# A change to a kernel

A Trainium2 kernel in raw Bass. Each change is traced through the code before it is run; then its result is given, and at the end why.

## The inputs

From the reference program:

~~~python
kernel_name = 'mk_flamingo_gated_d1_seqx_r2_9d30e7'
~~~

The reference program's inputs, by name, type and shape:

~~~text
x: float32 [4, 1024, 1024]
ctx_512: float32 [4, 1024, 256]
g_xattn: float32 [1]
g_ffn: float32 [1]
L0_xattn_W: float32 [1, 512]
L0_xattn_b: float32 [1]
L0_ffn_wg: float32 [1024, 8]
L0_ffn_W: float32 [8, 1024, 1024]
L0_ffn_b: float32 [8, 1024]
~~~

## The kernel

This version passes the check below. Parts that the changes do not touch are left out, as marked.

~~~python
from contextlib import ExitStack
import numpy as np
import concourse.bass as bass
from concourse import mybir
P = 128
F32 = mybir.dt.float32
F32R = mybir.dt.float32r
BF16 = mybir.dt.bfloat16
U32 = mybir.dt.uint32
I32 = mybir.dt.int32
ALU = mybir.AluOpType
ACT = mybir.ActivationFunctionType
AX = mybir.AxisListType
MIX = 0.6
EPS = 1e-5
def build(nc, x, ctx, g_xattn, g_ffn, mix_w, mix_b, wg, W, bias, out):
    B, S, H = x.shape
    D = ctx.shape[2]
    E = W.shape[0]
    N = B * S
    T = N // P
    K = H // P
    DC = D // P
    TB = S // P
    GR = 4
    NG = T // GR
    assert (K, TB, DC, E) == (8, 8, 2, 8) and T % GR == 0
    ROW = H + 16
    TOK, SQ, TH, MEAN, VAR, LG = H, H + 1, H + 2, H + 3, H + 4, H + 8
    RX = 16
    RTH = 4
    LEAD = 6
    Q, NB, QW = 4, 4, H // 4
    RING = 3
    TURN = 2 * RING
    SLOTS = -(-(2 * (E - 1) + N // P) // TURN) * TURN
    TAB = SLOTS + TURN
    HALVES = 2 * E
    HALF = H // 2
    NOBODY = 2 * N
    WR = 4
    x_t = x.rearrange("b (p c) h -> b c p h", c=TB)
    ctx_t = ctx.rearrange("b (p a c) d -> b a p (c d)", a=TB // GR, c=GR)
    out_rows = out.rearrange("b s h -> (b s) h")
    table = nc.dram_tensor("table", [E * N, ROW], F32, kind="Internal").ap()
    sj_row = nc.dram_tensor("sj_row", [B, S], F32, kind="Internal").ap()
    SCORED_BEHIND = {0: (2, 0, 2), 1: (2, 2, 4), 2: (3, 0, 2), 3: (3, 2, 4)}
    for g in range(4, NG):
        SCORED_BEHIND.update({2 * g - 2: (g, 0, 2), 2 * g - 1: (g, 2, 4)})
    st = ExitStack()
    with st:
        def sb(name, shape, dt=F32, where=st):
            return where.enter_context(nc.sbuf_tensor(name, shape, dt))
        def sem(name):
            return st.enter_context(nc.semaphore(name))
        ident = sb("ident", [P, P])
        eight_ones = sb("eight_ones", [P, E])
        ones_bf = sb("ones_bf", [P, P], BF16)
        lower_bf = sb("lower_bf", [P, P], BF16)
        gates = sb("gates", [P, 3])
        th2 = sb("th2", [P, 2])
        c2 = sb("c2", [P, 1])
        c_ln = sb("c_ln", [P, 1])
        nc_ln = sb("nc_ln", [P, 1])
        nc2h = sb("nc2h", [P, 1])
        c2h = sb("c2h", [P, 1])
        minus_half = sb("minus_half", [P, GR])
        minus_one = sb("minus_one", [P, 1])
        wcol = sb("wcol", [P, 2 * DC])
        wj_bc = sb("wj_bc", [P, DC, P])
        wg_sb = sb("wg_sb", [P, K, E])
        si_half = sb("si_half", [P, T])
        sj_col = sb("sj_col", [P, T])
        raw = sb("raw", [P, 2, 2, 6])
        ln_v = sb("ln_v", [P, GR])
        ln_r = sb("ln_r", [P, GR])
        ln_a = sb("ln_a", [P, T])
        ln_na = sb("ln_na", [P, GR])
        ln_ma = sb("ln_ma", [P, T])
        ln_b = sb("ln_b", [P, T])
        iota_pick = sb("iota_pick", [P, E])
        ebase = sb("ebase", [P, E])
        iota_slot = sb("iota_slot", [P, TAB])
        iota_p = sb("iota_p", [P, 1])
        cum0_f = sb("cum0_f", [P, E])
        cum = sb("cum", [P, 2, E], BF16)
        top = sb("top", [P, GR])
        pick = sb("pick", [P, GR, E])
        top_pick = sb("top_pick", [P, GR])
        onehot = sb("onehot", [P, 2, GR, E], BF16)
        hot_sum = sb("hot_sum", [P, E])
        place = sb("place", [P, GR, E])
        pos = sb("pos", [P, T], U32)
        cnt = sb("cnt", [P, E], I32)
        n_slots_i = sb("n_slots_i", [P, E], I32)
        n_slots = sb("n_slots", [P, E])
        slot_end = sb("slot_end", [P, E])
        slot_start = sb("slot_start", [P, E])
        total = sb("total", [P, E])
        row = sb("row", [P, TAB])
        row_f = sb("row_f", [P, TAB])
        limit = sb("limit", [P, TAB])
        slot_tab = sb("slot_tab", [P, 4, TAB], I32)
        in_place = sb("in_place", [P, 2], I32)
        n_filled = sb("n_filled", [P, 1], I32)
        beyond = sb("beyond", [P, TAB])
        scal = sb("scal", [P, RING, 8])
        ez = sb("ez", [P, E])
        scatter_row = sb("scatter_row", [P, RING], U32)
        bias_bc = sb("bias_bc", [P, 2, H])
        w_raw = sb("w_raw", [P, WR, NB, QW])
        zone = ExitStack()
        with zone:
            even_weights = sb("even_weights", [P, 2, K, H], F32, zone)
            xr = sb("xr", [P, RX, ROW], F32, zone)
            th = sb("th", [P, RTH, H], F32, zone)
            ctx_in = sb("ctx_in", [P, 2, GR * D], F32, zone)
            ctx_tr = sb("ctx_tr", [P, GR, DC, P], F32, zone)
            sj = sb("sj", [P, 2, P, TB], F32, zone)
            xc_tr = sb("xc_tr", [P, 2, K, P], F32, zone)
            zone_end = nc.sbuf_base
        w_row = even_weights[:, 0, 0, 0:2 * D]
        all_products = even_weights[:, :, :, :].rearrange("p a k o -> p (a k o)")[:, 2 * D:]
        lower_f, ones = th[:, RTH - 1, 0:P], th[:, RTH - 2, 0:P]
        after_start, start_by_slot = [ctx_tr[:, :, :, :].rearrange("p c d n -> p (c d n)")[:, TAB * E * j:TAB * E * (j + 1)]
                                      .rearrange("p (s e) -> p s e", e=E) for j in range(2)]
        sj_flat = sj[:, 0, :, :].rearrange("p n c -> p (n c)")
        end_by_slot = sj_flat[:, 0:TAB * E].rearrange("p (s e) -> p s e", e=E)
        n_begun, newest, nth, base, not_last, used, kinds = [
            sj_flat[:, TAB * (E + j):TAB * (E + j + 1)] for j in range(7)]
        wt = sb("wt", [P, 4, 2, K, HALF], F32R)
        rows = sb("rows", [P, RING, ROW])
        xb = sb("xb", [P, 2, NB, QW])
        xt = sb("xt", [P, RING, 2, K, P], F32R)
        rb = sb("rb", [P, H])
        if zone_end > nc.sbuf_base:
            sb("gap", [P, (zone_end - nc.sbuf_base) // 4])
        pair = [st.enter_context(nc.psum_tensor(f"pair{i}", [P, 2 * HALF], F32)) for i in range(4)]
        xt_ps, out_ps = pair[0:2], pair[0:2]
        cut_a, cut_b = pair[2], pair[3]
        lgt_ps, small = pair[3][0:E, 0:HALF].rearrange("e (r n) -> e r n", r=GR), pair[3][:, HALF:2 * HALF]
        lg_ps = small[:, 0:GR * E].rearrange("p (r e) -> p r e", e=E)
        rank_ps = small[:, 64:64 + GR * E].rearrange("p (r e) -> p r e", e=E)
        tot_ps = pair[3][:, 0:E]
        lgt = bias_bc[0:E, 1, 0:HALF].rearrange("e (r n) -> e r n", r=GR)
        gates_landed = sem("gates_landed")
        wcol_landed = sem("wcol_landed")
        w_row_landed = sem("w_row_landed")
        wg_landed = sem("wg_landed")
        bias_landed = sem("bias_landed")
        x_landed = [sem(f"x_landed{s}") for s in range(RX)]
        ctx_landed = [sem(f"ctx_landed{s}") for s in range(2)]
        row_stored = [sem(f"row_stored{s}") for s in range(RX)]
        w_landed = [sem(f"w_landed{s}") for s in range(WR)]
        xb_landed = [sem(f"xb_landed{s}") for s in range(2)]
        rows_landed = [sem(f"rows_landed{s}") for s in range(2)]
        out_stored = [sem(f"out_stored{s}") for s in range(2)]
        pool_step = sem("pool_step")
        dve_step = sem("dve_step")
        pool_passed = sem("pool_passed")
        dve_passed = sem("dve_passed")
        act_passed = sem("act_passed")
        ones_ready = sem("ones_ready")
        masks_ready = sem("masks_ready")
        tanh_ready = sem("tanh_ready")
        scales_ready = sem("scales_ready")
        wj_ready = sem("wj_ready")
        ctx_turned = sem("ctx_turned")
        ctx_copied = sem("ctx_copied")
        sj_summed = sem("sj_summed")
        sj_col_ready = sem("sj_col_ready")
        sj_stored = sem("sj_stored")
        sj_landed = sem("sj_landed")
        ln_b_ready = sem("ln_b_ready")
        sj_ready = sem("sj_ready")
        si_ready = sem("si_ready")
        raw_ready = sem("raw_ready")
        mv_ready = sem("mv_ready")
        tok_ready = sem("tok_ready")
        th_ready = sem("th_ready")
        lin_ready = sem("lin_ready")
        xc_ready = sem("xc_ready")
        sq_ready = sem("sq_ready")
        xc_turned = sem("xc_turned")
        xc_copied = sem("xc_copied")
        routed = sem("routed")
        lgt_copied = sem("lgt_copied")
        by_token = sem("by_token")
        hot_ready = sem("hot_ready")
        ranked = sem("ranked")
        pos_ready = sem("pos_ready")
        cum_ready = sem("cum_ready")
        totalled = sem("totalled")
        slots_told = sem("slots_told")
        limits_told = sem("limits_told")
        w_turned = sem("w_turned")
        w_hi_ready = sem("w_hi_ready")
        w_ready = sem("w_ready")
        xb_turned = sem("xb_turned")
        xt_hi_ready = sem("xt_hi_ready")
        xt_ready = sem("xt_ready")
        var_ready = sem("var_ready")
        rstd_ready = sem("rstd_ready")
        esum_ready = sem("esum_ready")
        rec_ready = sem("rec_ready")
        mean_part = sem("mean_part")
        gate_part = sem("gate_part")
        gate_ready = sem("gate_ready")
        rb_ready = sem("rb_ready")
        base_ready = sem("base_ready")
        summed = sem("summed")
        finished = sem("finished")
        block = st.enter_context(nc.Block())
        def ctx_home(g):
            return pair[(2, 0)[g]]
        def ctx_turned_home(g):
            return xc_tr[:, 1, :, :].rearrange("p (c d) n -> p c d n", c=GR) if g else ctx_tr[:, :, :, :]
        def sj_sum(g):
            return ctx_home(g)[:, 0:HALF].rearrange("p (c n) -> p c n", c=GR)
        def slot_of(t):
            return t % RX
        def tile_of(rows_of, t):
            return rows_of[t // TB, t % TB]
        def group_of(rows_of, g):
            return rows_of[g // 2, g % 2]
        def in_blocks(rows_of, q):
            return rows_of[:, QW * q:QW * (q + 1)].rearrange("(b i) c -> i b c", b=NB)
        def blocked(tile):
            return tile.rearrange("p b (k j) -> p k b j", j=32)
        def turned(ps):
            return ps[:, :].rearrange("p (k b i) -> p k b i", k=K, b=NB)
        def load_blocks(engine, row0, u):
            for q in (0, 2, 1, 3):
                engine.dma_start(xb[32 * q:32 * (q + 1), u % 2, :, :],
                                 in_blocks(table[bass.ds(row0, P), :], q)).then_inc(xb_landed[u % 2], 16)
        def load_rows(engine, row0, u, place):
            engine.dma_start(rows[:, bass.ds(place, 1), :].rearrange("p a h -> p (a h)"),
                             table[bass.ds(row0, P), :]).then_inc(rows_landed[u % 2], 16)
        @block.sync
        def _(sp):
            for g in range(2):
                sp.dma_start(ctx_in[:, g, :], group_of(ctx_t, g)).then_inc(ctx_landed[g], 16)
            for t in range(4):
                sp.dma_start(xr[:, t, 0:H], tile_of(x_t, t)).then_inc(x_landed[t], 16)
            def load_context(g):
                if g < 4:
                    sp.wait_ge(ctx_turned, g - 1)
                sp.wait_ge(si_ready, g - 1)
                sp.dma_start(ctx_in[:, g % 2, :], group_of(ctx_t, g)).then_inc(ctx_landed[g % 2], 16)
            def spread_scores(b):
                sp.wait_ge(sj_col_ready, 2 * b)
                sp.dma_start(sj_row[b:b + 1, :].rearrange("a (p c) -> (a p) c", c=TB),
                             sj_col[:, TB * b:TB * (b + 1)]).then_inc(sj_stored, 16)
                sp.wait_ge(sj_stored, 16 * b)
                if b > 1:
                    sp.wait_ge(th_ready, TB * (b - 1))
                sp.dma_start(sj[:, b % 2, :, :].rearrange("p n c -> p (n c)"),
                             sj_row[b:b + 1, :].to_broadcast([P, S])).then_inc(sj_landed, 16)
            sp.dma_start(wg_sb[:, :, :], wg.rearrange("(k p) e -> p k e", p=P)).then_inc(wg_landed, 16)
            for t in range(4, 6):
                sp.dma_start(xr[:, t, 0:H], tile_of(x_t, t)).then_inc(x_landed[t], 16)
            for g in (2, 3):
                load_context(g)
            for t in range(6, 12):
                sp.dma_start(xr[:, t, 0:H], tile_of(x_t, t)).then_inc(x_landed[t], 16)
            load_context(4)
            for t in range(12, RX):
                sp.dma_start(xr[:, t, 0:H], tile_of(x_t, t)).then_inc(x_landed[t], 16)
            spread_scores(1)
            load_context(5)
            sp.dma_start(bias_bc[:, 0, :], bias[0:1, :].to_broadcast([P, H])).then_inc(bias_landed, 16)
            def load_piece(e, m):
                for q in (0, 2, 1, 3):
                    sp.dma_start(w_raw[32 * q:32 * (q + 1), m % WR, :, :],
                                 in_blocks(W[e, P * m:P * (m + 1), :], q)).then_inc(w_landed[m % WR], 16)
            def load_piece_of(n, m):
                w_rows = W.rearrange("e o h -> (e o) h")
                for q in (0, 2, 1, 3):
                    sp.dma_start(w_raw[32 * q:32 * (q + 1), m, :, :],
                                 in_blocks(w_rows[bass.ds(HALF * n + P * m, P), :], q)).then_inc(w_landed[m], 16)
            for g in (6, 7):
                load_context(g)
            for t in range(RX, T):
                if t == 19:
                    spread_scores(2)
                if t == 26:
                    spread_scores(3)
                sp.wait_ge(row_stored[slot_of(t)], 16)
                sp.dma_start(xr[:, slot_of(t), 0:H], tile_of(x_t, t)).then_inc(x_landed[slot_of(t)], 16)
            for m in range(WR):
                load_piece(0, m)
            for m in range(WR, K):
                sp.wait_ge(w_turned, m - WR + 1)
                load_piece(0, m)
            for s in range(RX):
                sp.wait_ge(row_stored[s], 16 * (T // RX))
            load_blocks(sp, 0, 0)
            load_rows(sp, 0, 0, 0)
            sp.wait_ge(slots_told, 1)
            def row_of(t):
                return sp.value_load(slot_tab[0:1, 2, t:t + 1], min_val=0, max_val=E * N - P)
            load_blocks(sp, row_of(1), 1)
            load_rows(sp, row_of(1), 1, 1)
            sp.wait_ge(xb_turned, 1)
            load_blocks(sp, row_of(2), 2)
            for m in range(WR):
                sp.wait_ge(w_turned, K - WR + m + 1)
                load_piece(1, m)
            with sp.Fori(0, SLOTS // 2) as i:
                for r in range(2):
                    t = 2 * i + r
                    work = sp.value_load(slot_tab[0:1, 0, bass.ds(t, 1)], min_val=0, max_val=3)
                    with sp.If(work > 0):
                        sp.wait_ge(xb_turned, t + 2)
                        load_blocks(sp, sp.value_load(slot_tab[0:1, 2, bass.ds(t + 3, 1)], min_val=0,
                                                      max_val=E * N - P), r + 3)
                        with sp.If(work > 1):
                            n = sp.value_load(slot_tab[0:1, 3, bass.ds(t, 1)], min_val=2, max_val=HALVES - 1)
                            with sp.If(n < HALVES - 1):
                                n = sp.value_load(slot_tab[0:1, 3, bass.ds(t, 1)], min_val=2, max_val=HALVES - 2)
                                for m in range(WR):
                                    sp.wait_ge(w_turned, WR * n + m + 1)
                                    load_piece_of(n + 1, m)
                            with sp.Else():
                                sp.nop()
                            with sp.If(work < 3):
                                e = sp.value_load(slot_tab[0:1, 1, bass.ds(t, 1)], min_val=0, max_val=E - 2)
                                sp.wait_ge(w_ready, K * e + K + 1)
                                sp.dma_start(bias_bc[:, bass.ds((e + 1) % 2, 1), :].rearrange("p a h -> p (a h)"),
                                             bias[bass.ds(e + 1, 1), :].to_broadcast([P, H])).then_inc(bias_landed, 16)
                            with sp.Else():
                                sp.nop()
                            sp.nop()
                        with sp.Else():
                            sp.nop()
                        sp.nop()
                    with sp.Else():
                        sp.nop()
        @block.gpsimd
        def _(pool):
            steps = [0]
            def link(ins):
                steps[0] += 1
                ins.then_inc(pool_step, 1)
                pool.wait_ge(pool_step, steps[0])
            def settled(done, value):
                pool.wait_ge(done, value)
                pool.sem_inc(pool_passed, 1)
            nc.gpsimd.memset(minus_half[:, :], -0.5)
            nc.gpsimd.memset(minus_one[:, :], -1.0)
            nc.gpsimd.memset(xr[:, :, VAR + 1:LG], 0.0)
            link(nc.gpsimd.memset(ident[:, :], 0.0))
            nc.gpsimd.memset(eight_ones[:, :], 1.0)
            link(nc.gpsimd.memset(ones, 1.0))
            pool.sem_inc(ones_ready, 1)
            link(nc.gpsimd.affine_select(out=ident[:, :], in_=ident[:, :], compare_op=ALU.not_equal, fill=1.0,
                                         base=0, pattern=[[-1, P]], channel_multiplier=1))
            nc.gpsimd.tensor_copy(ones_bf[:, :], ones)
            link(nc.gpsimd.affine_select(out=lower_f, in_=ones, compare_op=ALU.is_gt, fill=0.0,
                                         base=0, pattern=[[1, P]], channel_multiplier=-1))
            nc.gpsimd.tensor_copy(lower_bf[:, :], lower_f).then_inc(masks_ready, 1)
            nc.gpsimd.iota(iota_pick[:, :], [[-1, E]], base=E, channel_multiplier=0,
                           allow_small_or_imprecise_dtypes=True)
            nc.gpsimd.iota(ebase[:, :], [[N, E]], base=0, channel_multiplier=0,
                           allow_small_or_imprecise_dtypes=True)
            nc.gpsimd.iota(iota_slot[:, :], [[1, TAB]], base=0, channel_multiplier=0,
                           allow_small_or_imprecise_dtypes=True)
            nc.gpsimd.iota(iota_p[:, :], [[0, 1]], base=0, channel_multiplier=1,
                           allow_small_or_imprecise_dtypes=True)
            link(nc.gpsimd.iota(cum0_f[:, :], [[N // P, E]], base=0, channel_multiplier=0,
                                allow_small_or_imprecise_dtypes=True))
            nc.gpsimd.tensor_copy(cum[:, 0, :], cum0_f[:, :]).then_inc(cum_ready, 1)
            pool.wait_ge(scales_ready, 1)
            def of_group(g, col):
                s = slot_of(GR * g)
                return xr[:, s:s + GR, col:col + 1].rearrange("p r a -> p (r a)")
            def norm_some(t0, n):
                s, some = slot_of(t0), slice(t0, t0 + n)
                def of_some(col):
                    return xr[:, s:s + n, col:col + 1].rearrange("p r a -> p (r a)")
                pool.wait_ge(mv_ready, t0 + n)
                link(nc.gpsimd.tensor_scalar(ln_v[:, 0:n], of_some(VAR), EPS, None, ALU.add))
                link(nc.gpsimd.tensor_tensor(ln_r[:, 0:n], ln_v[:, 0:n], minus_half[:, 0:n], ALU.pow))
                link(nc.gpsimd.tensor_scalar(ln_na[:, 0:n], ln_r[:, 0:n], nc_ln[:, 0:1], -1.0, ALU.mult, ALU.add))
                link(nc.gpsimd.tensor_tensor(ln_ma[:, some], of_some(MEAN), ln_na[:, 0:n], ALU.mult))
                link(nc.gpsimd.tensor_scalar(ln_a[:, some], ln_r[:, 0:n], c_ln[:, 0:1], 1.0, ALU.mult, ALU.add))
            def tokens(g):
                nc.gpsimd.iota(of_group(g, TOK).bitcast(I32), [[1, GR]],
                               base=S * (g // 2) + GR * (g % 2), channel_multiplier=TB).then_inc(tok_ready, 1)
            def norm_scalars(g):
                norm_some(GR * g, GR)
                tokens(g)
            def shift(t):
                pool.wait_ge(th_ready, t + 1)
                nc.gpsimd.tensor_scalar(ln_b[:, t:t + 1], xr[:, slot_of(t), TH:TH + 1], nc2h[:, 0:1],
                                        ln_ma[:, t:t + 1], ALU.mult, ALU.add).then_inc(ln_b_ready, 1)
            def linear(t):
                s = slot_of(t)
                pool.wait_ge(ln_b_ready, t + 1)
                nc.gpsimd.tensor_scalar(xr[:, s, 0:H], xr[:, s, 0:H], ln_a[:, t:t + 1], ln_b[:, t:t + 1],
                                        ALU.mult, ALU.add).then_inc(lin_ready, 1)
            def store(t):
                s = slot_of(t)
                pool.wait_ge(pos_ready, t // GR + 1)
                pool.wait_ge(tok_ready, t // GR + 1)
                pool.wait_ge(sq_ready, t + 1)
                nc.gpsimd.indirect_dma_start(
                    out=table, out_offset=bass.IndirectOffsetOnAxis(ap=pos[:, t:t + 1], axis=0),
                    in_=xr[:, s, :], in_offset=None,
                    bounds_check=E * N - 1, oob_is_err=False).then_inc(row_stored[s], 16)
            norm_some(0, 2)
            for t in range(2):
                shift(t)
                linear(t)
            norm_some(2, 2)
            tokens(0)
            for t in range(T):
                g, r = t // GR, t % GR
                if t + 2 < T:
                    shift(t + 2)
                    linear(t + 2)
                if r == 1 and g + 1 < NG:
                    norm_scalars(g + 1)
                if r == 3 and g > 0:
                    store(GR * (g - 1))
                    store(GR * (g - 1) + 1)
                if r < 2 and g > 1:
                    store(GR * (g - 2) + 2 + r)
            for t in range(T - GR - 2, T):
                store(t)
            def slot_scalars(u, n, k, k2):
                settled(rows_landed[k2], 16 * n + 16)
                nc.gpsimd.tensor_scalar(scal[:, k, 0:1], rows[:, k, SQ:SQ + 1], 1.0 / H, EPS,
                                        ALU.mult, ALU.add).then_inc(var_ready, 1)
                nc.gpsimd.tensor_scalar(scal[:, k, 1:2], rows[:, k, TH:TH + 1], c2h[:, 0:1], c2[:, 0:1],
                                        ALU.mult, ALU.add).then_inc(mean_part, 1)
                settled(var_ready, u + 1)
                nc.gpsimd.tensor_tensor(scal[:, k, 2:3], scal[:, k, 0:1], minus_half[:, 0:1],
                                        ALU.pow).then_inc(rstd_ready, 1)
                settled(mean_part, u + 1)
                nc.gpsimd.tensor_tensor(scal[:, k, 3:4], scal[:, k, 1:2], rows[:, k, MEAN:MEAN + 1], ALU.add)
                settled(esum_ready, u + 1)
                nc.gpsimd.tensor_tensor(scal[:, k, 5:6], scal[:, k, 4:5], minus_one[:, :], ALU.pow).then_inc(rec_ready, 1)
                settled(rec_ready, u + 1)
                nc.gpsimd.tensor_tensor(scal[:, k, 6:7], scal[:, k, 5:6], th2[:, 1:2], ALU.mult).then_inc(gate_part, 1)
                settled(gate_part, u + 1)
                nc.gpsimd.tensor_tensor(scal[:, k, 7:8], scal[:, k, 6:7], scal[:, k, 2:3], ALU.mult).then_inc(
                    gate_ready, 1)
                settled(rb_ready, u + 1)
                nc.gpsimd.tensor_tensor(rows[:, k, 0:H], rows[:, k, 0:H], rb[:, :], ALU.add).then_inc(base_ready, 1)
            slot_scalars(0, 0, 0, 0)
            pool.wait_ge(slots_told, 1)
            pool.wait_ge(limits_told, 1)
            def slot(t, r, i):
                slot_scalars(t + 1, RING * i + (r + 1) // 2, (r + 1) % RING, (r + 1) % 2)
                if r > 1:
                    settled(out_stored[r % 2], 16 * RING * i + 16 * (r // 2))
                else:
                    with pool.If(i > 0):
                        settled(out_stored[r % 2], 16 * RING * i)
                    with pool.Else():
                        pool.nop()
                settled(finished, t + 3)
                nc.gpsimd.indirect_dma_start(
                    out=out_rows,
                    out_offset=bass.IndirectOffsetOnAxis(ap=scatter_row[:, r % RING:r % RING + 1], axis=0),
                    in_=rows[:, r % RING, 0:H], in_offset=None,
                    bounds_check=N - 1, oob_is_err=False).then_inc(out_stored[r % 2], 16)
            with pool.Fori(0, SLOTS // TURN) as i:
                with pool.If(pool.value_load(slot_tab[0:1, 0, bass.ds(TURN * i, 1)], min_val=0, max_val=3) > 0):
                    slot(TURN * i, 0, i)
                    for r in range(1, TURN):
                        t = TURN * i + r
                        work = pool.value_load(slot_tab[0:1, 0, bass.ds(t, 1)], min_val=0, max_val=3)
                        with pool.If(work > 0):
                            slot(t, r, i)
                        with pool.Else():
                            pool.nop()
                    pool.nop()
                with pool.Else():
                    pool.nop()
            held = [pool.value_load(in_place[0:1, s:s + 1], min_val=E, max_val=SLOTS) for s in range(2)]
            filled = pool.value_load(n_filled[0:1, 0:1], min_val=2 * E, max_val=SLOTS)
            for s in range(2):
# ... lines 485 to 490 left out
        def _(act):
            def settled(done, value):
                act.wait_ge(done, value)
                act.sem_inc(act_passed, 1)
            def context_copy(g):
                act.wait_ge(ctx_turned, g + 1)
                nc.scalar.activation(ctx_turned_home(g).rearrange("p c d n -> p (c d n)"), ctx_home(g)[:, :],
                                     ACT.Copy).then_inc(ctx_copied, 1)
            def first_scores(g):
                act.wait_ge(sj_summed, g + 1)
                nc.scalar.activation(sj[:, 0, :, GR * g:GR * (g + 1)].rearrange("p n c -> p c n"),
                                     sj_sum(g), ACT.Identity, bias=gates[:, 2:3]).then_inc(sj_ready, 1)
# ... lines 503 to 516 left out
            def square(t):
                act.wait_ge(xc_ready, t + 1)
                nc.scalar.activation(th[:, t % RTH, :], xr[:, slot_of(t), 0:H], ACT.Square,
                                     accum_out=xr[:, slot_of(t), SQ:SQ + 1]).then_inc(sq_ready, 1)
            def copy_turned(t):
                act.wait_ge(xc_turned, t + 1)
                if t >= 2:
                    act.wait_ge(routed, t - 1)
                nc.scalar.activation(xc_tr[:, t % 2, :, :].rearrange("p k n -> p (k n)"), xt_ps[t % 2][:, :],
                                     ACT.Copy).then_inc(xc_copied, 1)
            def logits_copy(g):
                act.wait_ge(routed, GR * (g + 1))
                if g:
                    act.wait_ge(by_token, g)
                nc.scalar.activation(lgt, lgt_ps, ACT.Copy).then_inc(lgt_copied, 1)
# ... lines 532 to 554 left out
            square(T - 1)
            logits_copy(NG - 1)
            def cut_high(n, m, place, ps):
                act.wait_ge(w_turned, WR * n + m + 1)
                nc.scalar.activation(
                    wt[:, bass.ds(place, 1), 0, :, P * m:P * (m + 1)].rearrange("p a k o -> p (a k) o"),
                    ps[:, :].rearrange("p (k o) -> p k o", k=K), ACT.Copy).then_inc(w_hi_ready, 1)
            def xt_high(u, k, ps):
                act.wait_ge(xb_turned, u + 1)
                nc.scalar.activation(xt[:, bass.ds(k, 1), 0, :, :].rearrange("p a k n -> p (a k n)"), ps[:, :],
                                     ACT.Copy).then_inc(xt_hi_ready, 1)
            def scalar_of(k, j):
                return scal[:, bass.ds(k, 1), j:j + 1].rearrange("p a b -> p (a b)")
            def exp_sum(u, k):
                settled(rstd_ready, u + 1)
                nc.scalar.activation(ez[:, :], rows[:, bass.ds(k, 1), LG:LG + E].rearrange("p a e -> p (a e)"), ACT.Exp,
                                     scale=scalar_of(k, 2), accum_out=scalar_of(k, 4)).then_inc(esum_ready, 1)
            def scaled_bias(u, k, e, par):
                settled(bias_landed, 16 * e + 16)
                settled(gate_ready, u + 1)
                if not isinstance(u, int):
                    settled(base_ready, u)
                nc.scalar.activation(rb[:, :], bias_bc[:, bass.ds(par, 1), :].rearrange("p a h -> p (a h)"),
                                     ACT.Identity, bias=scalar_of(k, 3), scale=scalar_of(k, 6)).then_inc(rb_ready, 1)
# ... lines 579 to 592 left out
                    def table_of(j, u, top):
                        return act.value_load(slot_tab[0:1, j, bass.ds(u, 1)], min_val=0, max_val=top)
# ... lines 595 to 621 left out
        def _(dve):
            steps = [0]
            def link(ins):
                steps[0] += 1
                ins.then_inc(dve_step, 1)
                dve.wait_ge(dve_step, steps[0])
            def mark(ins):
                steps[0] += 1
                ins.then_inc(dve_step, 1)
                return steps[0]
            def after(step):
                dve.wait_ge(dve_step, step)
            def settled(done, value):
                dve.wait_ge(done, value)
                dve.sem_inc(dve_passed, 1)
# ... lines 637 to 640 left out
            def products_at(n):
                return all_products[:, D * n:D * (n + 1)]
# ... lines 643 to 663 left out
            def stats(t):
                s = slot_of(t)
                dve.wait_ge(x_landed[s], 16 * (t // RX + 1))
                for h in range(2):
                    last = nc.vector.bn_stats(raw[:, t % 2, h, :], xr[:, s, HALF * h:HALF * (h + 1)])
                last.then_inc(raw_ready, 1)
            def moments(t):
                dve.wait_ge(raw_ready, t + 1)
                nc.vector.bn_aggr(xr[:, slot_of(t), MEAN:MEAN + 2],
                                  raw[:, t % 2, :, :].rearrange("p a b -> p (a b)")).then_inc(mv_ready, 1)
            def add_tanh(t):
                s = slot_of(t)
                dve.wait_ge(lin_ready, t + 1)
                nc.vector.scalar_tensor_tensor(out=xr[:, s, 0:H], in0=th[:, t % RTH, :], scalar=c2[:, 0:1],
                                               in1=xr[:, s, 0:H], op0=ALU.mult, op1=ALU.add).then_inc(xc_ready, 1)
            def per_expert(ap):
                return ap.unsqueeze(2).to_broadcast([P, GR, E])
            def choose(g):
                s, lg = slot_of(GR * g), lg_ps
                dve.wait_ge(by_token, g + 1)
                link(nc.vector.reduce_max(top[:, :], lg, AX.X))
                link(nc.vector.tensor_tensor(pick[:, :, :], lg, per_expert(top[:, :]), ALU.is_equal))
                link(nc.vector.tensor_tensor(pick[:, :, :], pick[:, :, :],
                                             iota_pick[:, :].unsqueeze(1).to_broadcast([P, GR, E]), ALU.mult))
                link(nc.vector.reduce_max(top_pick[:, :], pick[:, :, :], AX.X))
                nc.vector.tensor_tensor(xr[:, s:s + GR, LG:LG + E], lg, per_expert(top[:, :]), ALU.subtract)
                nc.vector.tensor_tensor(onehot[:, g % 2, :, :], pick[:, :, :], per_expert(top_pick[:, :]),
                                        ALU.is_equal).then_inc(hot_ready, 1)
            def position(g):
                hot = onehot[:, g % 2, :, :]
                dve.wait_ge(hot_ready, g + 1)
                link(nc.vector.reduce_sum(hot_sum[:, :], hot.rearrange("p r e -> p e r"), AX.X))
                dve.wait_ge(cum_ready, g + 1)
                nc.vector.tensor_tensor(cum[:, (g + 1) % 2, :], cum[:, g % 2, :], hot_sum[:, :],
                                        ALU.add).then_inc(cum_ready, 1)
                dve.wait_ge(ranked, g + 1)
                link(nc.vector.tensor_tensor(place[:, :, :], rank_ps, hot, ALU.mult))
                with nc.allow_low_precision("whole numbers below 2**15"):
                    nc.vector.reduce_sum(pos[:, GR * g:GR * (g + 1)], place[:, :, :], AX.X).then_inc(pos_ready, 1)
# ... lines 703 to 717 left out
            for t in range(T):
# ... lines 719 to 726 left out
                if r == 1 and g > 0:
                    choose(g - 1)
                if t in SCORED_BEHIND:
                    score(*SCORED_BEHIND[t])
            def turn_weights(n, m, ps):
                if m > 1:
                    dve.wait_ge(w_ready, WR * n + m - 1)
                dve.wait_ge(w_landed[m], 64 * n + 64)
                nc.vector.transpose(turned(ps), blocked(w_raw[:, m, :, :])).then_inc(w_turned, 1)
            def cut_low(n, m, place, ps):
                dve.wait_ge(w_hi_ready, WR * n + m + 1)
                where = wt[:, bass.ds(place, 1), :, :, P * m:P * (m + 1)]
                nc.vector.tensor_tensor(where[:, :, 1].rearrange("p a k o -> p (a k) o"),
                                        ps[:, :].rearrange("p (k o) -> p k o", k=K),
                                        where[:, :, 0].rearrange("p a k o -> p (a k) o").bitcast(F32),
                                        ALU.subtract).then_inc(w_ready, 1)
            def turn_rows(u, n, k, ps):
                dve.wait_ge(xb_landed[k], 64 * n + 64)
                nc.vector.transpose(turned(ps), blocked(xb[:, k, :, :])).then_inc(xb_turned, 1)
            def xt_low(u, k, ps):
                dve.wait_ge(xt_hi_ready, u + 1)
                where = xt[:, bass.ds(k, 1), :, :, :]
                nc.vector.tensor_tensor(where[:, :, 1].rearrange("p a k n -> p (a k n)"), ps[:, :],
                                        where[:, :, 0].rearrange("p a k n -> p (a k n)").bitcast(F32),
                                        ALU.subtract).then_inc(xt_ready, 1)
            def finish(t, r, k):
                settled(base_ready, t + 1)
                mine = rows[:, bass.ds(k, 1), :]
                nc.vector.tensor_scalar(scatter_row[:, bass.ds(k, 1)], mine[:, :, TOK:TOK + 1]
                                        .rearrange("p a b -> p (a b)").bitcast(I32),
                                        beyond[:, bass.ds(t, 1)], None, ALU.max)
                settled(summed, t + 2)
                row_of = mine[:, :, 0:H].rearrange("p a h -> p (a h)")
                nc.vector.scalar_tensor_tensor(out=row_of, in0=out_ps[r % 2][:, :],
                                               scalar=scal[:, bass.ds(k, 1), 7:8].rearrange("p a b -> p (a b)"),
                                               in1=row_of, op0=ALU.mult, op1=ALU.add).then_inc(finished, 1)
# ... lines 763 to 765 left out
            cut_low(0, 0, 0, cut_a)
            choose(NG - 1)
            cut_low(0, 1, 0, pair[1])
            position(NG - 1)
            dve.sem_inc(finished, 2)
            turn_weights(0, 2, cut_a)
# ... lines 772 to 775 left out
            def per_slot(ap):
                return ap.unsqueeze(1).to_broadcast([P, TAB, E])
# ... lines 778 to 842 left out
                    def rows_cut(behind, t=t):
                        xt_low(t + 2, behind, cut_a)
                        dve.wait_ge(xt_ready, t + 3)
# ... lines 846 to 867 left out
        def _(pe):
# ... lines 869 to 872 left out
            def turn_context(g):
                pe.wait_ge(ctx_landed[g], 16)
                for c in range(GR):
                    for d in range(DC):
                        n = DC * c + d
                        last = nc.tensor.transpose(ctx_home(g)[:, P * n:P * (n + 1)],
                                                   ctx_in[:, g, P * n:P * (n + 1)], ident[:, :])
                last.then_inc(ctx_turned, 1)
            def sum_rows(g):
                pe.wait_ge(ctx_copied, g + 1)
                for d in range(DC):
                    last = nc.tensor.matmul(sj_sum(g), wj_bc[:, d, :], ctx_turned_home(g)[:, :, d, :],
                                            start=(d == 0), stop=(d == DC - 1))
                last.then_inc(sj_summed, 1)
            def turn_tile(t):
                pe.wait_ge(xc_ready, t + 1)
                if t >= 2:
                    pe.wait_ge(xc_copied, t - 1)
                for k in range(K):
                    last = nc.tensor.transpose(xt_ps[t % 2][:, P * k:P * (k + 1)],
                                               xr[:, slot_of(t), P * k:P * (k + 1)], ident[:, :])
                last.then_inc(xc_turned, 1)
            def route(t):
                pe.wait_ge(xc_copied, t + 1)
                g, r = t // GR, t % GR
                if r == 0 and g > 0:
                    pe.wait_ge(lgt_copied, g)
                for k in range(K):
                    last = nc.tensor.matmul(lgt_ps[:, r, :], wg_sb[:, k, :], xc_tr[:, t % 2, k, :],
                                            start=(k == 0), stop=(k == K - 1))
                last.then_inc(routed, 1)
            def logits_by_token(g):
                pe.wait_ge(lgt_copied, g + 1)
                if g:
                    pe.wait_ge(pos_ready, g)
                for r in range(GR):
                    last = nc.tensor.matmul(lg_ps[:, r, :], lgt[:, r, :], ident[0:E, 0:E], start=True, stop=True)
                last.then_inc(by_token, 1)
            def rank(g):
                pe.wait_ge(hot_ready, g + 1)
                pe.wait_ge(cum_ready, g + 1)
                nc.tensor.matmul(rank_ps, ones_bf[:, :],
                                 cum[:, g % 2, :].unsqueeze(1).to_broadcast([P, GR, E]), start=True, stop=False)
                for r in range(GR - 1):
                    nc.tensor.matmul(rank_ps[:, r + 1:GR, :], ones_bf[:, :],
                                     onehot[:, g % 2, r, :].unsqueeze(1).to_broadcast([P, GR - 1 - r, E]),
                                     start=False, stop=False)
                nc.tensor.matmul(rank_ps, lower_bf[:, :], onehot[:, g % 2, :, :],
                                 start=False, stop=True).then_inc(ranked, 1)
# ... lines 922 to 941 left out
            route(T - 1)
            logits_by_token(NG - 1)
            rank(NG - 1)
            pe.wait_ge(cum_ready, NG + 1)
            nc.tensor.matmul(tot_ps, ones_bf[:, :], cum[:, NG % 2, :], start=True, stop=True).then_inc(totalled, 1)
            for n in range(60):
                nc.tensor.matmul(pair[0][:, 0:HALF], ones_bf[:, :],
                                 lower_bf[:, :].unsqueeze(1).to_broadcast([P, GR, P]), start=True, stop=True)
            def multiply(t, r, e, place):
                pe.wait_ge(xt_ready, t + 1)
                pe.wait_ge(finished, t + 1)
                for h in range(2):
                    pe.wait_ge(w_ready, K * e + WR * (h + 1))
                    for k in range(K):
                        for n, (x_part, w_part) in enumerate(((0, 0), (0, 1), (1, 0))):
                            last = nc.tensor.matmul(
                                out_ps[r % 2][:, HALF * h:HALF * (h + 1)], xt[:, r % RING, x_part, k, :],
                                wt[:, bass.ds(place + h, 1), w_part, k, :].rearrange("p a o -> p (a o)"),
                                start=(k == 0 and n == 0), stop=(k == K - 1 and n == 2))
                last.then_inc(summed, 1)
# ... lines 962 to 972 left out
def kernel(**inputs):
# ... lines 974 to 978 left out
    for name in names:
        a = np.ascontiguousarray(inputs[name])
        arrays[f"in_{name}"] = a
        args.append(nc.dram_tensor(f"in_{name}", a.shape, mybir.dt.from_np(a.dtype), kind="ExternalInput").ap())
    shape = inputs["x"].shape
    args.append(nc.dram_tensor("out_x", shape, F32, kind="ExternalOutput").ap())
# ... lines 985 to 988 left out
~~~

## The check

Each version is built for the chip and then run in the instruction-level simulator with its race detector on. The run must end, and the outputs must be finite and agree with the reference within bounds. A version can fail by a data race, a semaphore race, a deadlock, NaN or inf, wrong values, a read of memory that it has not written, or a refusal by the build. The simulator fills memory that was never written with NaN and refuses most reads of bytes that still belong to an earlier tile.

## Change 1, to the kernel above

~~~diff
--- before.py
+++ after.py
@@ -45,8 +45,7 @@
     table = nc.dram_tensor("table", [E * N, ROW], F32, kind="Internal").ap()
     sj_row = nc.dram_tensor("sj_row", [B, S], F32, kind="Internal").ap()
     SCORED_BEHIND = {0: (2, 0, 2), 1: (2, 2, 4), 2: (3, 0, 2), 3: (3, 2, 4)}
-    for g in range(4, NG):
-        SCORED_BEHIND.update({2 * g - 2: (g, 0, 2), 2 * g - 1: (g, 2, 4)})
+    SCORED_BEHIND.update({GR * (g - 3) + c: (g, c, c + 1) for g in range(4, NG) for c in range(GR)})
     st = ExitStack()
     with st:
         def sb(name, shape, dt=F32, where=st):
~~~

### Trace

1. The diff has one hunk.
 - The loop that gave each group g = 4..NG-1 two entries, keys 2g-2 and 2g-1 with column ranges (0,2) and (2,4), is removed.
 - One `update` gives each of those groups four entries, keys 4(g-3)+c with range (c, c+1).
 - The table is read only in the vector loop, `if t in SCORED_BEHIND: score(*SCORED_BEHIND[t])`. Touched through `score`: `ctx_in`, `si_half`, `sj_col`, `si_ready`, `sj_col_ready`. No shape or allocation changes.

2. Sizes. The assert gives TB = 8, so S = 1024. `spread_scores` runs for b = 1, 2, 3 and contexts up to group 7 are loaded, so B = 4, N = 4096, T = 32, NG = 8.
 - Old keys: g4 at 6,7; g5 at 8,9; g6 at 10,11; g7 at 12,13.
 - New keys: g4 at 4..7; g5 at 8..11; g6 at 12..15; g7 at 16..19.
 - No key collides with 0..3, and each group still covers columns 0..3 once. Group 4 ends at trip 7 as before; group 5 now ends at 11 instead of 9, group 6 at 15 instead of 11, group 7 at 19 instead of 13.

3. Are the scores late for their own tiles? Tiles of group g start at 4g: group 4 at 16, group 5 at 20, group 6 at 24, group 7 at 28. The ends at 7, 11, 15 and 19 stay ahead. The body of `score` and `half_tanh` are left out, so their inner waits are not judged.

4. Who else waits for a group? `load_context(g)` on the sync queue does `sp.wait_ge(si_ready, g - 1)` before overwriting `ctx_in[:, g % 2, :]`. That buffer held group g-2, so `si_ready` counts finished groups: g-1 means groups 0..g-2 are done.
 - Context 4 needs 3: group 2, trip 1.
 - Context 5 needs 4: group 3, trip 3.
 - Context 6 needs 5: group 4, trip 7.
 - Context 7 needs 6: group 5, formerly trip 9, now trip 11.

5. What stands behind context 7 on that queue? `for g in (6, 7): load_context(g)` comes directly before `for t in range(RX, T)`, whose first trip loads tile 16 into slot 0. The sync program issues in order, so tile 16 is not fetched until `si_ready` is 6, that is, until vector trip 11 has scored the last column of group 5.

6. Does the vector program need tile 16 before that? `stats(16)` does `dve.wait_ge(x_landed[0], 16 * (16 // 16 + 1))`, which is 32. The first load of slot 0 gives 16; the other 16 comes only from tile 16's load. The call to `stats` in the loop is among lines 719 to 726, left out. The printed constants and waits bound it:
 - `LEAD = 6` has no other printed use, and the sync queue preloads tiles 0..5 ahead of contexts 2 and 3, the shape of a lead of six.
 - Pool trip 1 runs `norm_scalars(1)`, which waits for `mv_ready` 8, before pool trip 2 can run `linear(4)`; `add_tanh(4)` needs that. So statistics must run at least about three tiles ahead in any case.
 With the lead of six, trip t takes the statistics of tile t+6, and trip 10 takes tile 16.

7. Run by hand with that lead. Trip 9: `stats(15)`, whose load is earlier than context 6 on the queue; score (5,1,2). Trip 10: `stats(16)` blocks on `x_landed[0]` ≥ 32. The `score` call stands at the end of the trip, so (5,2,3) and (5,3,4) have not been issued. `si_ready` stays 5. Sync blocks in `load_context(7)` at 6. Neither moves, and the vector queue is FIFO per the Trainium skill's TensorE page, so nothing later can pass the blocked wait. In the old table group 5 ended at trip 9, one trip before `stats(16)`. A lead of five still puts `stats(16)` at trip 11, before that trip's score.

8. Could slot 0's own wait change this? `row_stored[0]` comes from pool trip 7's `store(0)`, which needs only early tiles. It neither breaks nor causes the cycle.

9. Remaining waits. `spread_scores(2)` precedes tile 19 and needs `sj_col_ready` 4, groups 4 and 5, trip 11, while tile 19 is wanted at trip 13: closed. `spread_scores(3)` precedes tile 26 and needs group 7, trip 19, while tile 26 is wanted at trip 20: closed, by one trip.

10. Weighing. No new overwrite appears, because `si_ready` still guards `ctx_in`. The certain fault, given the six-tile lead, is a cycle: vector waits for tile 16, sync holds tile 16 behind context 7, and context 7 waits for a group that vector scores later. The remaining doubt is the unprinted placement of `stats`. The forecast is a deadlock around vector trip 10.

Verdict before the run: it deadlocks (chance of passing: 12 in 100).

### Result

The version deadlocked.

~~~text
DeadlockException: Deadlock detected!
simulate(): machine quiescent with 8 timeline(s) still parked — deadlock:
  Core 0: SP waits for DVE, DVE waits for SP.
  The program has branches, so an instruction said to be still to come may never run.
  Core 0: SP is stuck at I-89 (DMACopy, kernel.py:248): si_ready (Sem167) is 5 and must be >= 6. DVE I-3277 (EventSemaphore, just before kernel.py:676) would add 1, but comes 17 instructions after I-3249, where DVE is stuck; 2 more instructions would add to it.
  Core 0: DVE is stuck at I-3249 (BNStats, kernel.py:667): x_landed0 (Sem105) is 16 and must be >= 32. SP I-91 (DMACopy, kernel.py:288) would add 16, but comes 1 instruction after I-89, where SP is stuck.
  Core 0: ACT is stuck at I-1835 (EventSemaphore, just before kernel.py:524): xc_turned (Sem175) is 11 and must be >= 12. PE I-4877 (Matmult, kernel.py:891) would add 1, but comes 8 instructions after I-4869, where PE is stuck; 20 more instructions would add to it.
  Core 0: PL is stuck at I-934 (EventSemaphore, just before kernel.py:406): pos_ready (Sem182) is 1 and must be >= 2. DVE I-3259 (TensorReduce, kernel.py:701) would add 1, but comes 6 instructions after I-3249, where DVE is stuck; 6 more instructions would add to it.
  Core 0: PE is stuck at I-4869 (EventSemaphore, just before kernel.py:891): xc_ready (Sem173) is 11 and must be >= 12. DVE I-3266 (TensorScalarPtr, kernel.py:676) would add 1, but comes 10 instructions after I-3249, where DVE is stuck; 20 more instructions would add to it.
~~~

## Trying a fix

Step 7 of the trace found this fault. SP at I-89 has `si_ready` 5 and needs 6, and DVE at I-3249 has `x_landed0` 16 and needs 32. A repair must queue tiles 16 and 17 ahead of `load_context(7)`, since both have their statistics by trip 11, likely before its score.

~~~diff
--- before.py
+++ after.py
@@ -278,7 +278,8 @@
                     sp.dma_start(w_raw[32 * q:32 * (q + 1), m, :, :],
                                  in_blocks(w_rows[bass.ds(HALF * n + P * m, P), :], q)).then_inc(w_landed[m], 16)
-            for g in (6, 7):
-                load_context(g)
+            load_context(6)
             for t in range(RX, T):
+                if t == 18:
+                    load_context(7)
                 if t == 19:
                     spread_scores(2)
~~~

Group 5 ends at trip 11, which needs tiles up to 17; both are now issued first. Tile 18 is wanted at trip 12 and context 7 at trip 16, so neither waits backwards. `spread_scores(2)` and `spread_scores(3)` need trips 11 and 19, ahead of tiles 19 and 26. The wait on `si_ready` still guards `ctx_in`. The remaining risk lies in the unprinted body of `score`, where product slots might be reused with one column per call. Chance of passing: 85 in 100.

The patched version passed the check.

The run confirms that the loads' new order clears the cycle; the patched version was not run on a chip. It cures the fault and keeps the whole change. Context 7 now also stands behind the `row_stored` waits of tiles 16 and 17. "A repair must queue tiles 16 and 17 ahead" is too strong: a third `ctx_in` slot could relax the wait instead. The forecast's trips for statistics guess at left-out lines.

## Why change 1 failed

The rule is the code's own waits on in-order queues: a load may not wait for work that the vector queue reaches only after a wait for data whose own load is queued behind that load. The Trainium skill's TensorE page gives VectorE a strict FIFO. Before the change, group 5 was scored early enough for the sixth `si_ready` increment to come first. A chip would hang likewise (not run), since the skill's page on hangs lists unsatisfiable semaphore waits as a cause.

The trace in hindsight. Step 7 decided it, building on steps 4 and 5. Steps 6 and 7 rested on a guess, since the call to `stats` is left out; `LEAD = 6` was the evidence. The result settles that `stats(16)` comes before the sixth `si_ready` increment. On its own it does not name the trip at which the vector queue stuck; the trace covered 10 and 11, with a lead of six or five. The margins in step 9 rest on the same guess; the patched version, which keeps the new table, passed, so neither `spread_scores` wait deadlocked there.

To carry over. When work is spread over later trips of a loop, find every load on another in-order queue that waits for its completion count, and check what else is queued behind that load and which trip first needs it.
